# A change to a kernel

A Trainium2 kernel in raw Bass. Each change is traced through the code before it is run; then its result is given, and at the end why.

## The inputs

The reference program's inputs, by name, type and shape:

~~~text
x: float32 [6250, 256]
src: int32 [200000]
dst: int32 [200000]
L0_gnn_W: float32 [3, 256, 256]
L0_gnn_al: float32 [3, 8, 32]
L0_gnn_ar: float32 [3, 8, 32]
L0_gnn_b: float32 [3, 256]
L0_mix_Wq: float32 [256, 256]
L0_mix_Wkv: float32 [512, 256]
L0_mix_Wproj: float32 [256, 256]
L0_mix_bproj: float32 [256]
L0_ffn_gamma: float32 [256]
L0_ffn_beta: float32 [256]
L0_ffn_Wr: float32 [256, 8]
L0_ffn_br: float32 [8]
L0_ffn_W1: float32 [8, 256, 512]
L0_ffn_b1: float32 [8, 512]
L0_ffn_W2: float32 [8, 512, 256]
L0_ffn_b2: float32 [8, 256]
~~~

## The kernel

This version passes the check below. Parts that the changes do not touch are left out, as marked.

~~~python
import numpy as np
import concourse.bass as bass
from concourse import mybir
from contextlib import ExitStack
F32 = mybir.dt.float32
BF16 = mybir.dt.bfloat16
I32 = mybir.dt.int32
U32 = mybir.dt.uint32
U16 = mybir.dt.uint16
ALU = mybir.AluOpType
ACT = mybir.ActivationFunctionType
AX = mybir.AxisListType
P = 128
N = 6250
E = 200000
C = 256
H = 8
D = C // H
LAYERS = 3
NT = -(-N // P)
NP = NT * P
CH = 4
SLOT = CH * P
RING = 4
LISTS = 2 * RING
BATCH = 4
HALF = 2
LEAST = 5
CTL = 11
BLK = P + P // D
THIRD = 21846
CELL = 64
SHIFT = (SLOT // CELL).bit_length() - 1
CELLS = 32
EP = CELLS * CELL * P
NO_NODE = 65535
SLOTS_MAX = EP // SLOT + LISTS
TOTAL_MAX = NT * SLOTS_MAX
ROUNDS = TOTAL_MAX // P + 9
BIG = 4096
EXT = C + 3 * H
MSG = H * (D + 1)
ROW = MSG + 2 * H
UV = 2 * H
PARTS = 3
EXPERTS = 8
HID = 512
HB = HID // P
SLOPE = 0.2
LEAK = 0.01
EPS = 1e-5
R_LOGIT, R_MAX, R_INDEX, R_D, R_T, R_W12, R_W = 0, 8, 16, 24, 28, 32, 40
SAFE = 60.0
LOW = -1e30
K_ID, K_IOTA, K_BASE, K_VALID, K_CELL, K_CINV, K_TRI, K_LAST, K_MASK, K_ONE, K_NODE = (
# ... lines 56 to 58 left out
K_PREV = K_NODE + NT + 1
K_NEXT = K_PREV + NT
K_ALL = K_NEXT + NT
# ... lines 62 to 79 left out
def build(nc, a, out):
    es = ExitStack()
    with es:
        def sb(name, shape, dt=F32):
            return es.enter_context(nc.sbuf_tensor(name, shape, dt))
        def sem(name):
            return es.enter_context(nc.semaphore(name))
        table = [nc.dram_tensor(f"table{l}", (NP, ROW), F32).ap() for l in range(LAYERS)]
        xnT_d = nc.dram_tensor("xnT_d", (NT, P, C), F32).ap()
        qT_d = nc.dram_tensor("qT_d", (NT, P, C), F32).ap()
        ctl_d = nc.dram_tensor("ctl_d", (NT, CTL), I32).ap()
        row_lists = nc.dram_tensor("row_lists", (ROUNDS * P * SLOT * 2,), I32).ap()
        dst_lists = nc.dram_tensor("dst_lists", (ROUNDS * P * SLOT,), U16).ap()
        dst16_d = nc.dram_tensor("dst16_d", (EP,), U16).ap()
        kc = sb("kc", [P, K_ALL])
        ident, iota = kc[:, K_ID:K_IOTA], kc[:, K_IOTA:K_BASE]
        ones = kc[:, K_ONE:K_ONE + P]
        node = kc[:, K_NODE:K_PREV]
        base, valid = kc[:, K_BASE:K_VALID], kc[:, K_VALID:K_CELL]
        res = sb("res", [P, NT, C])
        wext = sb("wext", [P, LAYERS, 2, EXT])
        b_bc = sb("b_bc", [P, LAYERS, C])
        bproj = sb("bproj", [P, C])
        wqT = sb("wqT", [P, 2, C])
        wkvT = sb("wkvT", [P, 2, 2 * C])
        wpT = sb("wpT", [P, 2, C])
        w1 = sb("w1", [P, EXPERTS, 2, HID])
        w2 = sb("w2", [P, EXPERTS, HB, C])
        b1 = sb("b1", [P, EXPERTS * HB])
        b2 = sb("b2", [EXPERTS, C])
        wr = sb("wr", [P, 2, EXPERTS])
        gb = sb("gb", [P, 4])
        br = sb("br", [P, EXPERTS])
        eler = sb("eler", [P, NT, 3 * H])
        uvb = sb("uvb", [P, NT + 1, PARTS, UV], BF16)
        meta = sb("meta", [P, LISTS, CH, 2], I32)
        dstb = sb("dstb", [P, LISTS, SLOT], U16)
        iota_t = sb("iota_t", [P, P])
        gat = sb("gat", [P, RING, CH, ROW])
        dl = sb("dl", [P, CH])
        sel = sb("sel", [P, CH, P])
        selT = sb("selT", [P, SLOT], BF16)
        lg2 = sb("lg2", [P, CH, UV])
        lg = sb("lg", [P, CH, H])
        msg = sb("msg", [P, 2, CH, MSG])
        zb = sb("zb", [P, MSG], BF16)
        ctl = sb("ctl", [1, NT, CTL], I32)
        small = sb("small", [P, 256])
        ismall = sb("ismall", [P, 64], I32)
        bst = sb("bst", [P, 3, 6])
        bag = sb("bag", [P, 3, 2])
        deviate = sb("deviate", [P, 1])[:]
        warm = sb("warm", [P, 2])
        xn = sb("xn", [P, 2, C])
        xT = sb("xT", [P, 2, 2, P])
        hrow = sb("hrow", [P, 2, ROW])
        rec = sb("rec", [P, H])
        region = sb("region", [P, 3584])
        dcell = region[:, 0:CELLS * CELL].bitcast(I32).rearrange("p (a b) -> p a b", b=CELL)
        albc = region[:, 2048:2048 + LAYERS * C].rearrange("p (l c) -> p l c", c=C)
        arbc = region[:, 2816:2816 + LAYERS * C].rearrange("p (l c) -> p l c", c=C)
        d16 = msg[:, 0, :, :].rearrange("p c m -> p (c m)")[:, 0:EP // P // 2].bitcast(U16)
        hit = gat[:, :, :, :].rearrange("p a b c -> p (a b c)")
        kept_rows = hit[:, 0:4 * 2 * SLOT].rearrange("p (j w) -> p j w", j=4)
        list_at = ismall[:, 40:44]
        xnTs = region[:, 0:256].rearrange("p (b n) -> p b n", b=2)
        span_flag = ismall[0:1, 8:9]
        second = msg[:, 1, :, :].rearrange("p c m -> p (c m)")
        mv = second[:, 0:2 * NT].rearrange("p (t w) -> p t w", w=2)
        rstd = second[:, 2 * NT:3 * NT]
        seg = msg[:, 0, :, :].rearrange("p c m -> p (c m)")[:, 0:H * P].rearrange("p (h n) -> p h n", h=H)
        uv = region[:, 256:256 + NT * UV].rearrange("p (t w) -> p t w", w=UV)
        neg = region[:, 256:768]
        epos = region[:, 768:1280]
        kq = region[:, 1280:1792]
        vx = region[:, 1792:1792 + C + 1]
        ctxk = region[:, 2060:2060 + 2 * BLK].rearrange("p (b n) -> p b n", b=2)
        ats = region[:, 2316 + 8:2572 + 8]
        qTs = region[:, 2580:2836].rearrange("p (b n) -> p b n", b=2)
        den = region[:, 2836:2844].rearrange("p (b h) -> p b h", b=2)
        att = region[:, 2844:3100]
        gT = region[:, 0:1024].rearrange("p (s b n) -> p s b n", s=2, b=HB)
        yacc = region[:, 1024:1536].rearrange("p (s c) -> p s c", s=2)
        rt = region[:, 1536:1600]
        wT = region[0:EXPERTS, 1700:1828]
        mi8 = region[:, 1830:1838].bitcast(U32)
        def by_head(x):
            return x.rearrange("p (h d) -> p h d", h=H)
        bank = [es.enter_context(nc.psum_tensor(f"bank{i}", [P, 512], F32)) for i in range(8)]
        acc = bank[0]
        uv_p = bank[2]
        y_psum = (bank[1], bank[7])
        q_psum = bank[1][:, 0:C]
        tp = hp = bank[3]
        ex_p = bank[4][:, 0:CH * H].rearrange("p (c h) -> p c h", h=H)
        turned_p = (bank[6], bank[7]), (bank[0], bank[1])
        first_tp, first_hp = (tp, bank[2]), (bank[4], bank[5])
        bias_p = y_psum[1][:, C:2 * C]
        x_in, k_in, w_in, d_in, late_in, experts_in = map(sem, ("x_in", "k_in", "w_in", "d_in", "late_in", "experts_in"))
        ext_ready, var_ready, std_ready, ctl_ready = map(sem, ("ext_ready", "var_ready", "std_ready", "ctl_ready"))
        step_ready, step_summed = sem("step_ready"), sem("step_summed")
        turn_taken = sem("turn_taken")
        mask_ready, offset_ready, at_written, rows_in, rows_real, rows_turned, rows_whole, rows_kept, lists_kept = map(
            sem, ("mask_ready", "offset_ready", "at_written", "rows_in", "rows_real", "rows_turned", "rows_whole",
                  "rows_kept", "lists_kept"))
        ctl_out, ctl_in, zeros_ready = sem("ctl_out"), sem("ctl_in"), sem("zeros_ready")
        d16_ready, d16_out = sem("d16_ready"), sem("d16_out")
        xn_ready, xn_free, xT_psum, xT_ready = map(sem, ("xn_ready", "xn_free", "xT_psum", "xT_ready"))
        xT_out = [sem("xT_out0"), sem("xT_out1")]
        h_done, hp_free = ([sem(f"{n}{l}") for l in range(LAYERS)] for n in ("h_done", "hp_free"))
        row_out = [[sem(f"row_out{l}_{b}") for b in range(1 if l else 2)] for l in range(LAYERS)]
        (meta_in, list_ready, gathered, selT_ready, uv_ready, logit_ready, ex_ready,
         slot_done, tile_first, tile_last, half_ready, agg_done, acc_free) = (
            [sem(f"{n}{l}") for l in range(LAYERS)] for n in (
                "meta_in", "list_ready", "gathered",
                "selT_ready", "uv_ready", "logit_ready", "ex_ready", "slot_done", "tile_first", "tile_last",
                "half_ready", "agg_done", "acc_free"))
        xo_ready, xoT_psum, xoT_ready = (
            [sem(f"{n}{l}") for l in range(LAYERS - 1)] for n in ("xo_ready", "xoT_psum", "xoT_ready"))
        seg_free, seg_meta, seg_rows, seg_max, seg_turned = (
            [sem(f"{n}{l}") for l in range(LAYERS)] for n in ("seg_free", "seg_meta", "seg_rows", "seg_max", "seg_turned"))
        extremes, extremesT, spread, spread_done, span_ready, uvb_ready = map(
            sem, ("extremes", "extremesT", "spread", "spread_done", "span_ready", "uvb_ready"))
        selT_first = sem("selT_first")
        slot_in = [[sem(f"slot_in{l}_{r}") for r in range(RING)] for l in range(LAYERS)]
        xnT_in, mix_psum, exp_ready, kq_ready, mix_free, q_out, ctx_done, ctx_ready = map(
            sem, ("xnT_in", "mix_psum", "exp_ready", "kq_ready", "mix_free", "q_out",
                  "ctx_done", "ctx_ready"))
        qT_in, at_psum, at_ready, atT_psum, ats_ready, o_psum, o_free = map(
            sem, ("qT_in", "at_psum", "at_ready", "atT_psum", "ats_ready", "o_psum", "o_free"))
        f_var, f_std = sem("f_var"), sem("f_std")
        f_xn, f_tp, f_xT, f_lg, f_d, f_t, f_w, f_wT_p, f_wT, f_h, f_g, f_y, f_yd, f_acc = map(
            sem, ("f_xn", "f_tp", "f_xT", "f_lg", "f_d", "f_t", "f_w", "f_wT_p", "f_wT", "f_h", "f_g",
                  "f_y", "f_yd", "f_acc"))
        f_out = sem("f_out")
        ROWS = [[16 * (NT // 2 + 2), 16 * (NT // 2 + 1)]] + [[16 * (NT + 1), 0]] * (LAYERS - 1)
        LATE = 6
        AHEAD = LISTS
        block = es.enter_context(nc.Block())
        def tile_slots(eng, T, columns=(3, 9)):
            row = ctl[0:1, bass.ds(T, 1), columns[0]:columns[1]].rearrange("a b c -> a (b c)")
            _, values = nc.values_load_multi_w_load_instructions(row, engines=[eng.engine], min_val=0, max_val=TOTAL_MAX)
            return values
        def tile_loads(eng, T):
            row = ctl[0:1, bass.ds(T, 1), 0:5].rearrange("a b c -> a (b c)")
            _, values = nc.values_load_multi_w_load_instructions(row, engines=[eng.engine], min_val=0, max_val=EP - SLOT)
            return values
        def ring_rounds(eng):
            return eng.value_load(ctl[0:1, 0:1, 10:11].rearrange("a b c -> a (b c)"), min_val=NT // LISTS, max_val=TOTAL_MAX // LISTS)
        def exact_asked(eng, l):
            eng.wait_ge(ctl_in, 16)
            eng.wait_ge(span_ready, l + 1)
            return eng.value_load(span_flag, min_val=0, max_val=1)
        @block.sync
        def _(sp):
            sp.dma_start(dcell, a["dst"].rearrange("(p a b) -> p a b", p=P, b=CELL)).then_inc(d_in, 16)
            sp.dma_start(kc[:], a["consts"]).then_inc(k_in, 16)
            for l in range(LAYERS):
                sp.dma_start(wext[:, l, :, 0:C], a["W"][l].rearrange("(k p) c -> p k c", p=P)).then_inc(w_in, 16)
            sp.dma_start(albc, a["al"].rearrange("(a l) c -> a l c", a=1).to_broadcast([P, LAYERS, C])).then_inc(w_in, 16)
            sp.dma_start(arbc, a["ar"].rearrange("(a l) c -> a l c", a=1).to_broadcast([P, LAYERS, C])).then_inc(w_in, 16)
            sp.dma_start(res[:], a["x"].rearrange("(t p) c -> p t c", p=P)).then_inc(x_in, 16)
            for dst, src in ((b_bc[:], a["b"].rearrange("(a l) c -> a l c", a=1).to_broadcast([P, LAYERS, C])),
                             (bproj[:], a["bproj"].rearrange("(a c) -> a c", a=1).to_broadcast([P, C])),
                             (br[:], a["br"].rearrange("(a c) -> a c", a=1).to_broadcast([P, EXPERTS])),
                             (wqT[:], a["wqT"].rearrange("(k p) c -> p k c", p=P)),
                             (wkvT[:], a["wkvT"].rearrange("(k p) c -> p k c", p=P)),
                             (wpT[:], a["wpT"].rearrange("(k p) c -> p k c", p=P))):
                sp.dma_start(dst, src).then_inc(late_in, 16)
            sp.wait_ge(d16_ready, 1)
            sp.dma_start(dst16_d.rearrange("(p e) -> p e", p=P), d16).then_inc(d16_out, 16)
            sp.wait_ge(ctl_ready, 1)
            sp.dma_start(ctl_d, ismall[0:NT, 16:16 + CTL]).then_inc(ctl_out, 16)
            sp.wait_ge(ctl_out, 16)
            sp.dma_start(ctl[:], ctl_d.rearrange("(a t) c -> a t c", a=1)).then_inc(ctl_in, 16)
            def first_store(T, b):
                sp.wait_ge(xT_ready, T + 1)
                sp.dma_start(xnT_d[bass.ds(T, 1), :, :].rearrange("a p c -> (a p) c"),
                             xT[:, b, :, :].rearrange("p a b -> p (a b)")).then_inc(xT_out[b], 16)
                sp.wait_ge(hp_free[0], T + 3)
                sp.dma_start(table[0][bass.ds(T * P, P), :], hrow[:, b, :]).then_inc(row_out[0][b], 16)
            first_store(0, 0)
            with sp.Fori(0, NT // 2) as i:
                first_store(2 * i + 1, 1)
                first_store(2 * i + 2, 0)
            sp.wait_ge(ctl_in, 16)
            sp.wait_ge(d16_out, 16)
            for l in range(LAYERS):
                def edges_of(g, start, first):
                    return nc.s_assert_within(start + (g - first) * SLOT, 0, EP - SLOT,
                                              skip_runtime_bounds_check_because="a tile's slots end inside the padding")
                with sp.If(exact_asked(sp, l) > 0), sp.Fori(0, NT) as T:
                    start, _, last, shift, first = tile_loads(sp, T)
                    with sp.Fori(first, last + 1) as g:
                        sp.wait_ge(seg_free[l], g + shift)
                        sp.sem_inc(turn_taken, 1)
                        sp.dma_start(meta[:, 0, :, :].rearrange("p c w -> p (c w)"),
                                     a["edges"][bass.ds(2 * edges_of(g, start, first), SLOT * 2)].rearrange("(p f) -> p f", p=P)
                                     ).then_inc(seg_meta[l], 16)
                turned_lists = row_lists.rearrange("(r p k f) -> r p k f", p=P, k=P // BATCH, f=BATCH * CH * 2)
                def load_batch(b):
                    half = (b % 2) * BATCH
                    sp.dma_start(meta[:, bass.ds(half, BATCH), :, :].rearrange("p s c w -> p (s c w)"),
                                 turned_lists[bass.ds(b // (P // BATCH), 1), :, bass.ds(b % (P // BATCH), 1), :].rearrange("r p k f -> p (r k f)")
                                 ).then_inc(meta_in[l], 16)
                    sp.dma_start(dstb[:, bass.ds(half, BATCH), :].rearrange("p s e -> p (s e)"),
                                 dst_lists[bass.ds(b * (BATCH * SLOT), BATCH * SLOT)].rearrange("(a e) -> a e", a=1).to_broadcast([P, BATCH * SLOT])
                                 ).then_inc(meta_in[l], 16)
                if l == 0:
                    sp.wait_ge(lists_kept, 1)
                    rounds = ring_rounds(sp)
                sp.wait_ge(slot_done[l], BATCH - 1)
                load_batch(0)
                sp.wait_ge(meta_in[l], 32)
                sp.sem_inc(list_ready[l], BATCH - 1)
                if l == 0:
                    load_batch(1)
                    sp.wait_ge(meta_in[l], 64)
                    sp.sem_inc(list_ready[l], BATCH)
                    for dst, src in ((w1[:, :, :, :], a["W1"].rearrange("e (k p) h -> p e k h", p=P)),
                                     (w2[:, :, :, :], a["W2"].rearrange("e (k p) c -> p e k c", p=P)),
                                     (b1[:], a["b1"]), (b2[:], a["b2"]), (gb[:], a["gb"]),
                                     (wr[:], a["Wr"].rearrange("(k p) c -> p k c", p=P))):
                        sp.dma_start(dst, src).then_inc(experts_in, 16)
                with sp.Fori(2 if l == 0 else 1, LISTS // BATCH * rounds + 1) as b:
                    sp.wait_ge(slot_done[l], BATCH * b + (BATCH - 1))
                    sp.sem_inc(turn_taken, 1)
                    load_batch(b)
                    sp.wait_ge(meta_in[l], 32 * b + 32)
                    sp.sem_inc(list_ready[l], BATCH)
            sp.wait_ge(f_out, 16 * (NT + 2))
        @block.gpsimd
        def _(pool):
            pool.memset(zb[:], 0.0).then_inc(zeros_ready, 1)
            pool.memset(hrow[:], 1.0).then_inc(zeros_ready, 1)
            pool.wait_ge(ctl_in, 16)
            rounds = ring_rounds(pool)
            pool.wait_ge(d16_out, 16)
            def fetch_lists(i, j):
                at = bass.IndirectOffsetOnAxis(list_at[:, j:j + 1].bitcast(U32), 0)
                pool.wait_ge(at_written, pool.snap(4 * i + (j + 1)))
                pool.sem_inc(turn_taken, 1)
                pool.indirect_dma_start(kept_rows[:, j, :].bitcast(I32), None, a["edges"].rearrange("(s w) -> s w", w=2 * SLOT), at).then_inc(rows_in, 16)
                pool.indirect_dma_start(dstb[:, j, :], None, dst16_d.rearrange("(s w) -> s w", w=SLOT), at).then_inc(rows_in, 16)
            def keep_destinations(i, j):
                pool.dma_start(dst_lists[bass.ds((4 * i + j) * (P * SLOT), P * SLOT)].rearrange("(p w) -> p w", p=P), dstb[:, j, :]).then_inc(rows_kept, 16)
            def keep_rows(i, j):
                pool.wait_ge(rows_whole, pool.snap(4 * i + (j + 3)))
                pool.sem_inc(turn_taken, 1)
                pool.dma_start(row_lists[bass.ds((4 * i + j) * (P * SLOT * 2), P * SLOT * 2)].rearrange("(p w) -> p w", p=P),
                               kept_rows[:, j, :].bitcast(I32)).then_inc(rows_kept, 16)
            with pool.Fori(0, (rounds + 65) // 64) as i:
                for j in range(4):
                    fetch_lists(i, j)
                pool.wait_ge(rows_in, pool.snap(128 * i + 128))
                for j in range(4):
                    keep_destinations(i, j)
                for j in range(4):
                    keep_rows(i, j)
                pool.wait_ge(rows_kept, pool.snap(128 * i + 128))
                pool.sem_inc(turn_taken, 1)
            pool.sem_inc(lists_kept, 1)
            for l in range(LAYERS):
                def gather_row(m, r, c, s_done):
                    pool.indirect_dma_start(gat[:, r, c, :], None, table[l],
                                            bass.IndirectOffsetOnAxis(meta[:, m, c, 0:1].bitcast(U32), 0)
                                            ).then_inc(s_done, 16)
                def announce(r, turn):
                    pool.wait_ge(slot_in[l][r], 16 * CH * turn)
                    pool.sem_inc(gathered[l], 1)
                for b in range(len(row_out[l])):
                    if ROWS[l][b]:
                        pool.wait_ge(row_out[l][b], ROWS[l][b])
                with pool.If(exact_asked(pool, l) > 0), pool.Fori(0, NT) as T:
                    shift, first, _, _, last, _ = tile_slots(pool, T)
                    with pool.Fori(first, last + 1) as g:
                        pool.wait_ge(seg_meta[l], 16 * (g + shift))
                        pool.sem_inc(turn_taken, 1)
                        for c in range(CH):
                            gather_row(0, 0, c, seg_rows[l])
                pool.wait_ge(list_ready[l], 1)
                pool.wait_ge(slot_done[l], AHEAD)
                for c in range(CH):
                    gather_row(1, 1, c, slot_in[l][1])
                with pool.Fori(0, rounds) as i:
                    for j in range(LISTS):
                        m, before, r = (j + 2) % LISTS, (j + 1) % RING, (j + 2) % RING
                        if m % BATCH == 0:
                            pool.wait_ge(list_ready[l], LISTS * i + j + 2)
                            pool.sem_inc(turn_taken, 1)
                        pool.wait_ge(slot_done[l], LISTS * i + (j + 2 + AHEAD - RING))
                        pool.sem_inc(turn_taken, 1)
                        for c in range(CH):
# ... lines 373 to 377 left out
        def _(act):
            def row_copy(T, b, l, turn, psum):
                act.wait_ge(row_out[l][b], 16 * turn)
                act.wait_ge(h_done[l], T + 1)
                act.activation(by_head(hrow[:, b, 0:MSG])[:, :, 0:D], psum[:, 0:C].rearrange("p (h d) -> p h d", h=H), ACT.Copy)
                act.activation(hrow[:, b, MSG:ROW], psum[:, C:C + UV], ACT.Copy)
                act.activation(eler[:, bass.ds(T, 1), :].rearrange("p a c -> p (a c)"), psum[:, C:EXT], ACT.Copy).then_inc(hp_free[l], 1)
            for b in range(2):
# ... lines 386 to 389 left out
            def deviations(T, count, turn):
                act.wait_ge(var_ready, turn)
                act.activation(rstd[:, bass.ds(T, count)], rstd[:, bass.ds(T, count)], ACT.Sqrt).then_inc(std_ready, 1)
            deviations(0, 3, 1)
            def first_copy(T, b, turn):
                act.wait_ge(xT_out[b], 16 * turn)
                act.wait_ge(xT_psum, T + 1)
                act.activation(xT[:, b, :, :].rearrange("p a b -> p (a b)"), first_tp[b][:, 0:C], ACT.Copy).then_inc(xT_ready, 1)
            first_copy(0, 0, 1)
            def first_pair(i):
                first_copy(2 * i + 1, 1, i + 1)
                row_copy(2 * i, 0, 0, i + 1, first_hp[0])
                first_copy(2 * i + 2, 0, i + 2)
                row_copy(2 * i + 1, 1, 0, i + 1, first_hp[1])
# ... lines 404 to 410 left out
            def deviation(T):
                act.wait_ge(f_var, T + 1)
                act.activation(deviate, deviate, ACT.Sqrt).then_inc(f_std, 1)
            def gelu(T, e):
                act.wait_ge(f_h, EXPERTS * T + e + 1)
                for k in range(HB):
                    last = act.activation(gT[:, e % 2, k, :], bank[5 + e % 2][:, k * P:(k + 1) * P], ACT.Gelu,
                                          bias=b1[:, e * HB + k:e * HB + k + 1])
                last.then_inc(f_g, 1)
            def to_features(T):
                act.wait_ge(f_tp, T + 1)
                for c in range(2):
                    act.activation(xT[:, 0, c, :], tp[:, c * P:(c + 1) * P], ACT.Identity,
                                   bias=gb[:, 2 + c:3 + c], scale=gb[:, c:c + 1]).then_inc(f_xT, 1)
            def router_tanh(T):
                act.wait_ge(f_d, T + 1)
                act.activation(rt[:, R_T:R_T + 1], rt[:, R_D:R_D + 1], ACT.Tanh, scale=0.5).then_inc(f_t, 1)
            def weights_copy(T):
                act.wait_ge(f_wT_p, T + 1)
                act.activation(wT, hp[0:EXPERTS, P:2 * P], ACT.Copy).then_inc(f_wT, 1)
            def store_tile(T):
                act.wait_ge(f_acc, T + 1)
                act.wait_ge(f_out, 16 * (T + 2))
                act.dma_start(out[bass.ds(T * P, P), :], yacc[:, bass.ds(T % 2, 1), :].rearrange("p a c -> p (a c)")
                              ).then_inc(f_out, 16)
# ... lines 436 to 442 left out
                def warm_exp():
                    act.drain()
                    act.activation(warm[:, 1:2], warm[:, 0:1], ACT.Exp)
                def weigh(n):
                    act.wait_ge(logit_ready[l], n)
                    act.activation(ex_p, lg[:], ACT.Exp).then_inc(ex_ready[l], 1)
                def turned(T):
                    act.wait_ge(xoT_psum[l], T + 1)
                    act.activation(xT[:, 0, :, :].rearrange("p a b -> p (a b)"), tp[:, 0:C], ACT.Copy).then_inc(xoT_ready[l], 1)
                def next_rows(T):
                    row_copy(T, 0, l + 1, T + 1, hp)
                    act.drain()
                    act.dma_start(table[l + 1][bass.ds(T * P, P), :], hrow[:, 0, :]).then_inc(row_out[l + 1][0], 16)
# ... lines 456 to 471 left out
                def store_queries(T):
                    act.wait_ge(kq_ready, T + 1)
                    act.dma_start(qT_d[bass.ds(T, 1), :, :].rearrange("a p c -> (a p) c"), kq[:, C:2 * C]).then_inc(q_out, 16)
# ... lines 475 to 524 left out
                def last_tile(T, expert, following, done):
                    pairs(T, lambda part: experts(part, expert, following, done, True))
                def load_input(T):
                    act.dma_start(xnTs.rearrange("p b n -> p (b n)"),
                                  xnT_d[bass.ds(T, 1), :, :].rearrange("a p c -> (a p) c")).then_inc(xnT_in, 16)
                def load_queries(T):
                    act.dma_start(qTs.rearrange("p b n -> p (b n)"),
                                  qT_d[bass.ds(T, 1), :, :].rearrange("a p c -> (a p) c")).then_inc(qT_in, 16)
# ... lines 533 to 566 left out
        def _(dve):
            dve_v = nc.vector
            def res_tile(T):
                return res[:, bass.ds(T, 1), :].rearrange("p a c -> p (a c)")
# ... lines 571 to 578 left out
            NC = NT * CELLS
            h1 = hit[:, 0:NC].rearrange("p (t c) -> p t c", t=NT)
            h2 = hit[:, NC:2 * NC].rearrange("p (t c) -> p t c", t=NT)
            cells = [P, NT, CELLS]
            dve_v.tensor_tensor(h1, lo.unsqueeze(1).to_broadcast(cells), top.unsqueeze(2).to_broadcast(cells), ALU.is_le)
# ... lines 584 to 671 left out
            dve.wait_ge(w_in, 16 * (LAYERS + 2))
            hv = hit[:, 0:LAYERS * 2 * C].rearrange("p (l k c) -> p l k c", l=LAYERS, k=2)
            hr = hit[:, 0:LAYERS * 2 * C].rearrange("p (l h d) -> p l h d", l=LAYERS * 2, h=H)
            wflat = wext[:, :, :, :].rearrange("p l k c -> p (l k) c")
            for src, at in ((albc, C), (arbc, C + UV)):
                for l in range(LAYERS):
                    dve_v.tensor_tensor(hv[:, l], wext[:, l, :, 0:C], src[:, l:l + 1, :].to_broadcast([P, 2, C]), ALU.mult)
                dve.drain()
                dve_v.tensor_reduce(wflat[:, :, at:at + H], hr, AX.X, ALU.add)
                dve.drain()
            dve_v.tensor_scalar(wflat[:, :, C + H:C + UV], wflat[:, :, C:C + H], SLOPE, None, ALU.mult).then_inc(ext_ready, 1)
            dve.sem_inc(rows_whole, 2)
            dve.wait_ge(ctl_in, 16)
# ... lines 685 to 712 left out
            def real_rows(j):
                dve_v.tensor_copy(kept_rows[:, j, :], kept_rows[:, j, :].bitcast(I32)).then_inc(rows_real, 1)
            def whole_rows(i, j):
                dve.wait_ge(rows_turned, dve.snap(4 * i + (j + 1)))
                dve.sem_inc(turn_taken, 1)
                for half in range(2):
                    last = dve_v.tensor_copy(kept_rows[:, j, :].bitcast(I32).rearrange("p (s f) -> p f s", f=2 * CH)[:, half * CH:(half + 1) * CH, :],
                                             turned_p[j % 2][half][:].rearrange("p (f s) -> p f s", f=CH))
                last.then_inc(rows_whole, 1)
            with dve.Fori(0, groups) as i:
# ... lines 723 to 731 left out
            def stats(T, count):
                for j in range(count):
                    dve_v.bn_stats(bst[:, j, :], res_tile(T + j))
                dve.drain()
                for j in range(count):
                    dve_v.bn_aggr(bag[:, j, :], bst[:, j, :])
                dve.drain()
                dve_v.tensor_copy(mv[:, bass.ds(T, count), :], bag[:, 0:count, :])
                dve_v.tensor_scalar(rstd[:, bass.ds(T, count)], bag[:, 0:count, 1], EPS, None, ALU.add).then_inc(var_ready, 1)
            def inverse(T, count, turn):
                dve.wait_ge(std_ready, turn)
                dve.sem_inc(turn_taken, 1)
                dve_v.reciprocal(rstd[:, bass.ds(T, count)], rstd[:, bass.ds(T, count)])
                dve.drain()
            def first(T, b):
                dve.wait_ge(xn_free, T + 1)
                dve_v.tensor_scalar(xn[:, b, :], res_tile(T), mv[:, bass.ds(T, 1), 0:1].rearrange("p a b -> p (a b)"),
                                    rstd[:, bass.ds(T, 1)], ALU.subtract, ALU.mult).then_inc(xn_ready, 1)
# ... lines 750 to 760 left out
            def normalise(T):
                dve.wait_ge(f_std, T + 1)
                dve_v.reciprocal(deviate, deviate)
                dve.drain()
                dve_v.tensor_scalar(xn[:, 1, :], res_tile(T), bag[:, 0, 0:1], deviate, ALU.subtract, ALU.mult).then_inc(f_xn, 1)
# ... lines 766 to 788 left out
            def out_tile(T):
                return yacc[:, bass.ds(T % 2, 1), :].rearrange("p a c -> p (a c)")
            def gather_expert(T, e):
                dve.wait_ge(f_y, EXPERTS * T + e + 1)
                if e == 0:
                    dve.wait_ge(f_out, 16 * (T + 1))
                dve_v.scalar_tensor_tensor(out_tile(T), y_psum[e % 2][:, 0:C], rt[:, R_W + e:R_W + e + 1],
                                           res_tile(T) if e == 0 else out_tile(T), ALU.mult, ALU.add).then_inc(f_yd, 1)
                dve.drain()
            def finish_tile(T):
                dve.wait_ge(f_y, EXPERTS * T + EXPERTS)
                dve_v.tensor_tensor(out_tile(T), out_tile(T), bias_p, ALU.add)
                dve.drain()
                gather_expert(T, EXPERTS - 1)
                dve.sem_inc(f_acc, 1)
# ... lines 804 to 806 left out
                if part == 1 and T is not None:
                    weights(T)
                    gather_expert(T, 0)
                    gather_expert(T, 1)
                if part == 2:
                    if following is not None:
                        normalise(following)
                    if T is not None:
                        gather_expert(T, 2)
                        gather_expert(T, 3)
                if part == 3 and T is not None:
                    gather_expert(T, 4)
                    gather_expert(T, 5)
                if part == 4 and T is not None:
                    gather_expert(T, 6)
            def exact_maxima(l):
                dve.sem_inc(seg_free[l], 1)
                with dve.If(exact_asked(dve, l) > 0), dve.Fori(0, NT) as T:
                    shift, first, _, _, last, _ = tile_slots(dve, T)
                    dve_v.memset(seg, LOW)
                    with dve.Fori(first, last + 1) as g:
                        dve.wait_ge(seg_rows[l], 16 * CH * (g + shift))
                        dve_v.tensor_scalar(dl[:], meta[:, 0, :, 1:2].rearrange("p c w -> p (c w)"),
                                            base[:, bass.ds(T, 1)], None, ALU.subtract)
                        dve.drain()
                        for c in range(CH):
                            dve_v.tensor_scalar(sel[:, c, :], iota, dl[:, c:c + 1], LOW, ALU.not_equal, ALU.mult)
                        dve.drain()
                        for c in range(CH):
                            for h in range(H):
                                dve_v.scalar_tensor_tensor(seg[:, h, :], sel[:, c, :], gat[:, 0, c, MSG + h:MSG + h + 1],
                                                           seg[:, h, :], ALU.add, ALU.max)
                            dve.drain()
                        dve.sem_inc(seg_free[l], 1)
                    dve.sem_inc(seg_max[l], 1)
                    dve.wait_ge(seg_turned[l], T + 1)
                    for b in range(2):
                        dve_v.tensor_reduce(small[:, 96 + b * H // 2:96 + (b + 1) * H // 2],
                                            bank[6 + b][:, :].rearrange("p (h e) -> p h e", h=H // 2), AX.X, ALU.max)
                    dve.drain()
                    dve_v.tensor_copy(uv[:, bass.ds(T, 1), 0:H].rearrange("p a h -> p (a h)"), small[:, 96:96 + H])
                    dve.drain()
            def reference_logits(l):
                ext = eler[:, :, :].rearrange("p t c -> p c t")
                dve_v.tensor_reduce(small[:, 0:H], ext[:, 0:H, :], AX.X, ALU.max)
                dve_v.tensor_reduce(small[:, H:2 * H], ext[:, 0:H, :], AX.X, ALU.min)
                dve.drain()
                dve_v.tensor_scalar(small[:, H:2 * H], small[:, H:2 * H], -1.0, None, ALU.mult)
                dve.drain()
                dve.sem_inc(extremes, 1)
                dve.wait_ge(extremesT, l + 1)
                dve_v.tensor_reduce(small[0:2 * H, 16:17], tp[0:2 * H, 0:P], AX.X, ALU.max)
                dve.drain()
                dve_v.tensor_scalar(small[0:2 * H, 32:48], ident[0:2 * H, 0:2 * H], small[0:2 * H, 16:17], None, ALU.mult)
                dve.drain()
                dve.sem_inc(spread, 1)
                dve.wait_ge(spread_done, l + 1)
                dve_v.tensor_copy(small[:, 64:80], tp[:, 0:2 * H])
                dve.drain()
                dve_v.tensor_tensor(small[:, 80:80 + H], small[:, 64:64 + H], small[:, 64 + H:80], ALU.add)
                dve_v.tensor_copy(uv[:, :, 0:H], small[:, 64:64 + H].unsqueeze(1).to_broadcast([P, NT, H]))
                dve.drain()
                dve_v.tensor_reduce(small[:, 88:89], small[:, 80:80 + H], AX.X, ALU.max)
                dve.drain()
                dve_v.tensor_scalar(span_flag, small[0:1, 88:89], SAFE, None, ALU.is_gt).then_inc(span_ready, 1)
                exact_maxima(l)
                er = eler[:, :, 2 * H:3 * H]
                u, v = uv[:, :, 0:H], uv[:, :, H:UV]
                hb = [P, NT, H]
                dve_v.tensor_tensor(u, u, er, ALU.add)
                dve.drain()
                dve_v.tensor_scalar(v, u, SLOPE, None, ALU.mult)
                dve.drain()
                c = hit[:, 0:NT * H].rearrange("p (t h) -> p t h", h=H)
                dve_v.tensor_tensor(c, u, v, ALU.max)
                dve.drain()
                dve_v.tensor_tensor(u, er, c, ALU.subtract)
                dve_v.tensor_scalar(v, er, SLOPE, None, ALU.mult)
                dve.drain()
                dve_v.tensor_tensor(v, v, c, ALU.subtract)
                dve.drain()
                flat = uv[:, :, :]
                rest = hit[:, 1024:1024 + NT * UV].rearrange("p (t c) -> p t c", c=UV)
                part = [uvb[:, 0:NT, i, :] for i in range(PARTS)]
                dve_v.tensor_copy(part[0], flat)
                dve.drain()
                dve_v.tensor_tensor(rest, flat, part[0], ALU.subtract)
                dve.drain()
                dve_v.tensor_copy(part[1], rest)
                dve.drain()
                dve_v.tensor_tensor(rest, rest, part[1], ALU.subtract)
                dve.drain()
                dve_v.tensor_copy(part[2], rest).then_inc(uvb_ready, 1)
            dve_v.memset(uvb[:, NT, :, :], 0.0)
            for l in range(LAYERS):
                dve.wait_ge(hp_free[l], NT + (2 if l == 0 else 1))
                if l == 0:
                    dve.wait_ge(lists_kept, 1)
                reference_logits(l)
                dve.drain()
                dve.sem_inc(slot_done[l], AHEAD)
                dve.sem_inc(selT_ready[l], AHEAD)
                dve.sem_inc(half_ready[l], AHEAD)
                dve.sem_inc(agg_done[l], 3)
                dve.sem_inc(acc_free[l], 1)
                dve.wait_ge(ctl_in, 16)
                if l == 1:
                    dve.sem_inc(o_free, 1)
                if l == 0:
                    dve.wait_ge(late_in, 16 * LATE)
                    dve_v.tensor_tensor(b_bc[:, 2, :], b_bc[:, 2, :], bproj[:], ALU.add)
                def selectT(g, T, done):
                    dve.wait_ge(list_ready[l], g)
                    dve_v.tensor_scalar(selT[:], dstb[:, bass.ds(g % LISTS, 1), :].rearrange("p a e -> p (a e)"),
                                        node[:, bass.ds(T, 1)], None, ALU.is_equal).then_inc(done, 1)
                selectT(1, 0, selT_first)
                def rows_of(g):
                    return gat[:, bass.ds(g % RING, 1), :, :].rearrange("p a c w -> p (a c) w")
                def logits(T, g, n, g_next, T_next, opening=False):
                    dve.wait_ge(uv_ready[l], n)
                    if l + 1 < LAYERS:
                        uv_e = uv_p[:, 0:CH * UV].rearrange("p (c w) -> p c w", w=UV)
                    else:
                        uv_e = lg2[:]
                        dve_v.tensor_reduce(uv_e, uv_p[:, 0:CH * PARTS * UV].rearrange("p (c k w) -> p c w k", k=PARTS, w=UV), AX.X, ALU.add)
                        dve.drain()
                    dve.wait_ge(gathered[l], g)
                    dve_v.tensor_tensor(lg2[:], rows_of(g)[:, :, MSG:ROW], uv_e, ALU.add)
                    dve.drain()
                    if opening:
                        dve_v.tensor_scalar(iota_t[:], iota, base[:, bass.ds(T, 1)], None, ALU.add)
                    dve_v.tensor_tensor(lg[:], lg2[:, :, 0:H], lg2[:, :, H:UV], ALU.max).then_inc(logit_ready[l], 1)
                    selectT(g_next, T_next, selT_ready[l])
                def messages(g, n):
                    dve.wait_ge(ex_ready[l], n)
                    dve_v.scalar_tensor_tensor(
                        msg[:, bass.ds(n % 2, 1), :, :].rearrange("p a c (h d) -> p (a c) h d", h=H),
                        ex_p.unsqueeze(3).to_broadcast([P, CH, H, D + 1]), 1.0,
                        rows_of(g)[:, :, 0:MSG].rearrange("p c (h d) -> p c h d", h=H), ALU.min, ALU.mult)
                def select(g, n, done):
                    for half, ready in enumerate((half_ready[l], done)):
                        at = half * HALF
                        dve.wait_ge(agg_done[l], dve.snap(2 * n + half))
                        dve_v.tensor_tensor(sel[:, at:at + HALF, :], iota_t[:].unsqueeze(1).to_broadcast([P, HALF, P]),
                                            meta[:, bass.ds(g % LISTS, 1), at:at + HALF, 1:2].rearrange("p a c w -> p (a c) w").to_broadcast([P, HALF, P]),
                                            ALU.is_equal).then_inc(ready, 1)
                xo = xn[:, 0, :]
                def divide(T, n_next):
                    dve.wait_ge(agg_done[l], dve.snap(2 * n_next + 1))
                    dve_v.tensor_scalar(rec[:], by_head(acc[:, 0:MSG])[:, :, D], 1e-37, None, ALU.max)
                    dve.drain()
                    dve_v.reciprocal(rec[:], rec[:])
                    dve.drain()
                    dve_v.tensor_tensor(by_head(xo), by_head(acc[:, 0:MSG])[:, :, 0:D],
                                        rec[:].unsqueeze(2).to_broadcast([P, H, D]), ALU.mult).then_inc(acc_free[l], 1)
                def activate(T):
                    dve.drain()
                    dve_v.tensor_tensor(xo, xo, b_bc[:, l, :], ALU.add)
                    dve.drain()
                    if l + 1 < LAYERS:
                        dve_v.scalar_tensor_tensor(xo, xo, LEAK, xo, ALU.mult, ALU.max).then_inc(xo_ready[l], 1)
                    else:
                        dve_v.tensor_tensor(res_tile(T), res_tile(T), xo, ALU.add)
                        dve.drain()
                        dve_v.bn_stats(bst[:, 0, :], res_tile(T))
                        dve.drain()
                        dve_v.bn_aggr(bag[:, 0, :], bst[:, 0, :])
                        dve.drain()
                        dve_v.tensor_scalar(deviate, bag[:, 0, 1:2], 1.0 + EPS, EPS * EPS, ALU.mult, ALU.add).then_inc(f_var, 1)
                def pairs(T, previous, after):
                    shift, first = tile_slots(dve, T, (3, 5))
                    n_first = dve.snap(first + shift)
                    logits(T, first, n_first, first + 1, T, True)
                    messages(first, n_first)
                    if l + 1 < LAYERS:
                        end1, end2, last, g_next, unshared = tile_slots(dve, T, (5, 10))
                    if previous is not None:
                        divide(previous, n_first)
                    select(first, n_first, tile_first[l])
                    if l + 1 == LAYERS:
                        end1, end2, last, g_next, unshared = tile_slots(dve, T, (5, 10))
                    if previous is not None:
# ... lines 989 to 993 left out
                        with dve.Fori(unshared, first + 2):
                            dve.sem_inc(slot_done[l], 1)
                    else:
                        dve.drain()
                        dve.sem_inc(slot_done[l], 1)
                    after(0)
                    for part, (begin, end) in enumerate(((first + 1, end1), (end1, end2), (end2, last))):
                        with dve.Fori(begin, end) as g:
                            n = dve.snap(g + shift)
                            logits(T, g, n, g + 1, T)
                            messages(g, n)
                            select(g, n, slot_done[l])
                        after(1 + part)
                    n_last = dve.snap(last + shift)
# ... lines 1008 to 1011 left out
                def attend(T):
                    at_p = bank[5][:, 0:2 * BLK].rearrange("p (b n) -> p b n", b=2)
                    dve.wait_ge(at_psum, T + 1)
                    dve_v.tensor_scalar(den, at_p[:, :, P:BLK], 1e-6, None, ALU.max)
                    dve.drain()
                    dve_v.reciprocal(den, den)
                    dve.drain()
                    dve_v.tensor_tensor(att.rearrange("p (b h d) -> p b h d", b=2, d=D), at_p[:, :, 0:P].rearrange("p b (h d) -> p b h d", d=D),
                                        den.unsqueeze(3).to_broadcast([P, 2, P // D, D]), ALU.mult).then_inc(at_ready, 1)
                def attended(T):
                    dve.wait_ge(o_psum, T + 1)
                    dve_v.tensor_tensor(res_tile(T), res_tile(T), bank[6][:, 0:C], ALU.add).then_inc(o_free, 1)
# ... lines 1024 to 1049 left out
                    def last_tile(T, expert, following, done):
                        def after(part):
                            if part == 0 and done is not None:
                                finish_tile(done)
                            experts(part, expert, following)
                            if part == 1 and following is not None:
                                activate(following)
                        pairs(T, following, after)
# ... lines 1058 to 1081 left out
        def _(pe):
# ... lines 1083 to 1110 left out
            def project(T, l, b, hp, s_before=None):
                pe.wait_ge(hp_free[l], T + 1)
                for k in range(2):
                    last = pe.matmul(hp[:, 0:EXT], xT[:, b, k, :], wext[:, l, k, :], start=(k == 0), stop=(k == 1))
                    if k == 0 and s_before is not None:
                        last.then_inc(s_before, 1)
                last.then_inc(h_done[l], 1)
            def turn_tile(src, s_done, tp=tp):
                pe.transpose(tp[:, 0:P], src[:, 0:P], ident)
                pe.transpose(tp[:, P:2 * P], src[:, P:C], ident).then_inc(s_done, 1)
            def first(T, b):
                pe.wait_ge(xn_ready, T + 2)
                turn_tile(xn[:, 1 - b, :], xT_psum, first_tp[1 - b])
                pe.wait_ge(xT_ready, T + 1)
                project(T, 0, b, first_hp[b], xn_free)
# ... lines 1126 to 1132 left out
            def zeros(dst, start, stop):
                return pe.matmul(dst, zb[:, 0:P], zb[:, 0:dst.shape[1]], start=start, stop=stop)
            def turn_next(T):
                pe.wait_ge(f_xn, T + 1)
                turn_tile(xn[:, 1, :], f_tp)
            def route(T):
                pe.wait_ge(f_xT, 2 * (T + 1))
                for c in range(2):
                    last = pe.matmul(hp[:, 0:EXPERTS], xT[:, 0, c, :], wr[:, c, :], start=(c == 0), stop=(c == 1))
                last.then_inc(f_lg, 1)
            def turn_weights(T):
                pe.wait_ge(f_w, T + 1)
                pe.matmul(hp[0:EXPERTS, P:2 * P], rt[:, R_W:R_W + EXPERTS], ident, start=True, stop=True).then_inc(f_wT_p, 1)
            def up(e):
                for k in range(HB):
                    for c in range(2):
                        last = pe.matmul(bank[5 + e % 2][:, k * P:(k + 1) * P], w1[:, e, c, k * P:(k + 1) * P],
                                         xT[:, 0, c, :], start=(c == 0), stop=(c == 1))
                last.then_inc(f_h, 1)
            def down(T, e):
                pe.wait_ge(f_g, EXPERTS * T + e + 1)
                pe.wait_ge(f_yd, EXPERTS * T + e + 1)
                if e + 1 == EXPERTS:
                    pe.wait_ge(f_wT, T + 1)
                    pe.matmul(bias_p, wT, b2[:], start=True, stop=True)
                for k in range(HB):
                    last = pe.matmul(y_psum[e % 2][:, 0:C], gT[:, e % 2, k, :], w2[:, e, k, :],
                                     start=(k == 0), stop=(k == HB - 1))
                last.then_inc(f_y, 1)
            def begin_experts(T):
                route(T)
                up(0)
                up(1)
                down(T, 0)
# ... lines 1167 to 1185 left out
            for l in range(LAYERS):
# ... lines 1187 to 1190 left out
                def prepare(T):
                    for c in range(CH):
                        if l + 1 < LAYERS:
                            for k in range(PARTS):
                                last = pe.matmul(uv_p[:, c * UV:(c + 1) * UV], selT[:, c * P:(c + 1) * P],
                                                 uvb[:, bass.ds(T, 1), k, :].rearrange("p a w -> p (a w)"), start=(k == 0), stop=(k + 1 == PARTS))
                        else:
                            last = pe.matmul(uv_p[:, c * PARTS * UV:(c + 1) * PARTS * UV], selT[:, c * P:(c + 1) * P],
                                             uvb[:, bass.ds(T, 1), :, :].rearrange("p a k w -> p (a k w)"), start=True, stop=True)
                    last.then_inc(uv_ready[l], 1)
                def prepare_next(m, T):
                    pe.wait_ge(selT_ready[l], m)
                    prepare(T)
# ... lines 1204 to 1216 left out
                def aggregate(m, whole, count, opens=False, closes=False):
                    for half, (ready, at_least) in enumerate(((half_ready[l], m), (whole, count))):
                        pe.wait_ge(ready, at_least)
                        for c in range(half * HALF, half * HALF + HALF):
                            last = pe.matmul(acc[:, 0:MSG], sel[:, c, :], msg[:, bass.ds(m % 2, 1), c, :].rearrange("p a m -> p (a m)"),
                                             start=opens and c == 0, stop=closes and c + 1 == CH)
                        last.then_inc(agg_done[l], 1)
                def pairs(T, after, opening=None):
                    shift, first = tile_slots(pe, T, (3, 5))
                    m0 = pe.snap(first + AHEAD)
                    n0 = pe.snap(m0 + shift)
                    if opening is not None:
                        begin_experts(opening)
                    prepare_next(n0, T)
                    m1, m2, m3 = (pe.snap(v + AHEAD) for v in tile_slots(pe, T, (5, 8)))
                    pe.wait_ge(acc_free[l], T + 1)
                    aggregate(n0, tile_first[l], T + 1, opens=True)
                    after(0)
                    for part, (begin, end) in enumerate(((m0 + 1, m1), (m1, m2), (m2, m3))):
                        with pe.Fori(begin, end) as m:
                            n = pe.snap(m + shift)
                            prepare_next(n, T)
                            aggregate(n, slot_done[l], m)
                        after(1 + part)
                    n3 = pe.snap(m3 + shift)
# ... lines 1242 to 1244 left out
                def turn_last(T):
                    pe.wait_ge(xo_ready[l], T + 1)
                    pe.wait_ge(hp_free[l + 1], T + 1)
                    turn_tile(xn[:, 0, :], xoT_psum[l])
                def add_context(T):
                    pe.wait_ge(kq_ready, T + 1)
                    for b in range(2):
                        last = pe.matmul(bank[6 + b][:, 0:C + 1], kq[:, b * P:(b + 1) * P], vx, start=False, stop=False)
                    last.then_inc(mix_free, 1)
                def project_last(T):
                    pe.wait_ge(xoT_ready[l], T + 1)
                    project(T, l + 1, 0, hp)
# ... lines 1257 to 1301 left out
                    def last_tile(T, expert, following):
                        pairs(T, lambda part: experts(part, expert, following), expert)
# ... lines 1304 to 1317 left out
def kernel(**inputs):
# ... lines 1319 to 1337 left out
    for name, array in named.items():
        arrays[f"in_{name}"] = np.ascontiguousarray(array)
        aps[name] = nc.dram_tensor(f"in_{name}", array.shape, mybir.dt.from_np(array.dtype), kind="ExternalInput").ap()
    out = nc.dram_tensor("out_x", (NP, C), F32, kind="ExternalOutput").ap()
# ... lines 1342 to 1346 left out
~~~

## The check

Each version is built for the chip and then run in the instruction-level simulator with its race detector on. The run must end, and the outputs must be finite and agree with the reference within bounds. A version can fail by a data race, a semaphore race, a deadlock, NaN or inf, wrong values, a read of memory that it has not written, or a refusal by the build. The simulator fills memory that was never written with NaN and refuses most reads of bytes that still belong to an earlier tile.

## Change 1, to the kernel above

~~~diff
--- before.py
+++ after.py
@@ -144,6 +144,7 @@
         list_at = ismall[:, 40:44]
         xnTs = region[:, 0:256].rearrange("p (b n) -> p b n", b=2)
         span_flag = ismall[0:1, 8:9]
+        scratch = msg[:, :, :, :].rearrange("p b c m -> p (b c m)")
         second = msg[:, 1, :, :].rearrange("p c m -> p (c m)")
         mv = second[:, 0:2 * NT].rearrange("p (t w) -> p t w", w=2)
         rstd = second[:, 2 * NT:3 * NT]
@@ -277,22 +278,29 @@
                                      a["edges"][bass.ds(2 * edges_of(g, start, first), SLOT * 2)].rearrange("(p f) -> p f", p=P)
                                      ).then_inc(seg_meta[l], 16)
                 turned_lists = row_lists.rearrange("(r p k f) -> r p k f", p=P, k=P // BATCH, f=BATCH * CH * 2)
-                def load_batch(b):
+                def load_rows(b):
                     half = (b % 2) * BATCH
                     sp.dma_start(meta[:, bass.ds(half, BATCH), :, :].rearrange("p s c w -> p (s c w)"),
                                  turned_lists[bass.ds(b // (P // BATCH), 1), :, bass.ds(b % (P // BATCH), 1), :].rearrange("r p k f -> p (r k f)")
                                  ).then_inc(meta_in[l], 16)
+                def load_destinations(b):
+                    half = (b % 2) * BATCH
                     sp.dma_start(dstb[:, bass.ds(half, BATCH), :].rearrange("p s e -> p (s e)"),
                                  dst_lists[bass.ds(b * (BATCH * SLOT), BATCH * SLOT)].rearrange("(a e) -> a e", a=1).to_broadcast([P, BATCH * SLOT])
                                  ).then_inc(meta_in[l], 16)
+                def load_batch(b):
+                    load_rows(b)
+                    load_destinations(b)
                 if l == 0:
                     sp.wait_ge(lists_kept, 1)
                     rounds = ring_rounds(sp)
                 sp.wait_ge(slot_done[l], BATCH - 1)
-                load_batch(0)
-                sp.wait_ge(meta_in[l], 32)
+                load_rows(0)
+                sp.wait_ge(meta_in[l], 16)
                 sp.sem_inc(list_ready[l], BATCH - 1)
+                load_destinations(0)
                 if l == 0:
+                    sp.wait_ge(meta_in[l], 32)
                     load_batch(1)
                     sp.wait_ge(meta_in[l], 64)
                     sp.sem_inc(list_ready[l], BATCH)
@@ -870,6 +878,8 @@
                 dve.drain()
                 dve_v.tensor_scalar(span_flag, small[0:1, 88:89], SAFE, None, ALU.is_gt).then_inc(span_ready, 1)
                 exact_maxima(l)
+                dve.drain()
+                dve.sem_inc(slot_done[l], AHEAD)
                 er = eler[:, :, 2 * H:3 * H]
                 u, v = uv[:, :, 0:H], uv[:, :, H:UV]
                 hb = [P, NT, H]
@@ -877,7 +887,7 @@
                 dve.drain()
                 dve_v.tensor_scalar(v, u, SLOPE, None, ALU.mult)
                 dve.drain()
-                c = hit[:, 0:NT * H].rearrange("p (t h) -> p t h", h=H)
+                c = scratch[:, 0:NT * H].rearrange("p (t h) -> p t h", h=H)
                 dve_v.tensor_tensor(c, u, v, ALU.max)
                 dve.drain()
                 dve_v.tensor_tensor(u, er, c, ALU.subtract)
@@ -886,7 +896,7 @@
                 dve_v.tensor_tensor(v, v, c, ALU.subtract)
                 dve.drain()
                 flat = uv[:, :, :]
-                rest = hit[:, 1024:1024 + NT * UV].rearrange("p (t c) -> p t c", c=UV)
+                rest = scratch[:, 1024:1024 + NT * UV].rearrange("p (t c) -> p t c", c=UV)
                 part = [uvb[:, 0:NT, i, :] for i in range(PARTS)]
                 dve_v.tensor_copy(part[0], flat)
                 dve.drain()
@@ -904,7 +914,6 @@
                     dve.wait_ge(lists_kept, 1)
                 reference_logits(l)
                 dve.drain()
-                dve.sem_inc(slot_done[l], AHEAD)
                 dve.sem_inc(selT_ready[l], AHEAD)
                 dve.sem_inc(half_ready[l], AHEAD)
                 dve.sem_inc(agg_done[l], 3)
@@ -919,6 +928,7 @@
                     dve.wait_ge(list_ready[l], g)
                     dve_v.tensor_scalar(selT[:], dstb[:, bass.ds(g % LISTS, 1), :].rearrange("p a e -> p (a e)"),
                                         node[:, bass.ds(T, 1)], None, ALU.is_equal).then_inc(done, 1)
+                dve.wait_ge(meta_in[l], 32)
                 selectT(1, 0, selT_first)
                 def rows_of(g):
                     return gat[:, bass.ds(g % RING, 1), :, :].rearrange("p a c w -> p (a c) w")
~~~

### Trace

1. Diff by hunk.
 - `scratch`: a flat view of `msg`, 2*CH*MSG fp32 per partition.
 - `load_batch` is split into `load_rows` (writes `meta`) and `load_destinations` (writes `dstb`). Each adds 16 to `meta_in[l]`.
 - Batch 0: rows, wait 16, `list_ready` +3, then destinations. Only `l == 0` then waits for 32.
 - `reference_logits`: after `exact_maxima`, a drain and `slot_done[l]` +8.
 - `c` and `rest` move from `hit` (the `gat` buffer) to `scratch`.
 - The `slot_done` +8 after `reference_logits` is removed.
 - DVE gains `dve.wait_ge(meta_in[l], 32)` before `selectT(1, 0, selT_first)`.

2. Size of `scratch`. MSG = 8*33 = 264, so the view has 2*4*264 = 2112 columns. `c` takes NT*H = 49*8 = 392. `rest` takes columns 1024 to 1024+784 = 1808. Both fit and do not overlap. No memory is added, and all operands are fp32 SBUF or the bf16 `uvb` slices as before.

3. Other tenants of `msg`. At layer 0, `d16` lies in half 0 and leaves by a DMA on `d16_out`. Pool waits `d16_out` before its list loop and later raises `lists_kept`, and DVE waits `lists_kept` before `reference_logits(0)`. `mv` and `rstd` lie at columns 1056 to 1203, under `rest`. They feed `first`, whose tiles are complete once `hp_free[0]` reaches NT+2, which DVE also waits for. Closed for layer 0.

4. `seg` in half 0 is read by PE when the exact path runs. DVE passes `dve.wait_ge(seg_turned[l], T + 1)` for every tile, and the added drain follows. The semaphore's PE line is left out, but DVE already relies on it when it refills `seg` for the next tile. For layers 1 and 2, does PE still read messages of the previous layer? DVE waits `hp_free[l]` at NT+1, and the last row copy behind it needs the projection of the last tile. That needs `xo`, made in `divide`, which waits `agg_done`. The last aggregation is therefore over before `c` is written. Later, `messages` writes `msg` on DVE after the drain that follows `reference_logits`. The move holds.

5. Early `slot_done` +8 and the gathers. Pool waits `list_ready` at 1 and `slot_done` at 8, then fills `gat` ring slot 1. In the loop j=0 waits 6, j=1 waits 7, j=2 waits 8 and j=3 waits 9. So slots 1, 2, 3 and 0 may fill while DVE finishes the logits. Does DVE still touch `gat` then? `c` and `rest` have left it, and the exact path's reads of `gat[:, 0, ...]` precede the drain. `kept_rows` was finished by `lists_kept`. Nothing in the rest of `reference_logits` names `hit`. The early release is sound for `gat`.

6. The same release and `meta`. SP's exact loop writes `meta[:, 0]`, and DVE's exact reads of it end before the drain. Pool's exact gathers from it have ended too, since DVE waited `seg_rows`. SP then passes `slot_done` at 3 and writes `meta` slots 0 to 3. Ordered.

7. What does `list_ready` = 3 now mean? Only rows are in. Pool reads only `meta`, so its wait is served. DVE's `selectT` reads `dstb[:, g % LISTS]` after `list_ready` at g. For g = 1, 2 and 3 it depends on the new wait, `meta_in[l]` at 32, because `list_ready` no longer covers `load_destinations(0)`. The question is whether 32 proves those destinations.

8. Layer 0 by hand. Rows(0) gives 16; SP waits 16, adds 3, issues destinations(0) and waits 32. Only rows(0) and destinations(0) exist before that point, so 32 can only be their sum. `load_batch(1)` is issued afterwards and raises the count to 64. DVE's wait for 32 is proof at layer 0.

9. Layer 1 by hand. SP passes `slot_done[1]` >= 3. The value is already 8, because the only opening increment is the single +8. Rows(0) is issued, and SP waits 16, so `meta_in[1]` = 16. SP adds 3 to `list_ready[1]` and issues destinations(0). The `if l == 0:` block is skipped, and so is its `sp.wait_ge(meta_in[l], 32)`. The Fori starts at b = 1 with `sp.wait_ge(slot_done[l], BATCH * b + (BATCH - 1))`, which is 7. The value 8 meets it at once. `load_batch(1)` then issues rows(1) and destinations(1), each adding 16 to the same `meta_in[1]`, with destinations(0) still in flight.

10. Can DVE's 32 come from the wrong DMA? From 16, rows(1) alone brings the count to 32, and engine increments of all three DMAs can mix. The DMA page of the Trainium skill states that two DMAs in flight sharing one semaphore can let a wait pass before the first has landed, and that completion is not FIFO per issuing engine. Issuing both on SP therefore does not order their completion. The next SP wait, `32 * b + 32` = 64, covers all four but comes after the mixing, and DVE does not wait for 64.

11. Is there another line that holds DVE back? `selectT(1, ...)` also waits `list_ready[1]` >= 1, met by the 3 raised before destinations(0) was issued. `late_in`, `ctl_in` and the drains concern other buffers. So nothing orders the write of `dstb` slots 0 to 3 with the read of slot 1. Layer 2 is the same. DVE has the rest of `reference_logits` to run, so the data may well have landed in the simulated timing; the missing order stands on every schedule.

12. Was this hole in the old code? There SP waited 32 before `list_ready` +3 and before `load_batch(1)`, and DVE never waited on `meta_in`. Within batch 1, two DMAs share the count, but the wait for 64 needs both in full. The defect is new.

13. Deadlock check. SP needs `slot_done` at 3, raised before DVE waits on `meta_in`. At layer 0 SP also needs `lists_kept`, which Pool raises without DVE's logits. `meta_in` reaches 32 in each layer, and no cycle appears. Left-out pieces of `pairs` and `find_lists` are not guessed at.

14. Forecast. The `scratch` move and the early gathers close. The fault met first should be the wait for `meta_in[1]` >= 32, which increments of destinations(0), rows(1) and destinations(1) can all meet: a semaphore race. The unordered `dstb` access at layer 1 is its consequence and the second candidate. Wrong values are only possible on an unlucky schedule.

Verdict before the run: it fails with a semaphore race (chance of passing: 6 in 100).

### Result

The version failed with a semaphore race.

~~~text
SemaphoreRace: DVE (I-4836) waits for semaphore $144 meta_in1 >= 32, which can be met by SP (I-405) (incremented it to 16), SP (I-408) (incremented it to 32) and also by SP (I-405) (incremented it to 16), SP (I-453) (incremented it to 64): on hardware the wait may pass after either.
~~~

## Trying a fix

Steps 9 and 10 found this fault. In the message, `I-405` and `I-408` are likely `load_rows(0)` and `load_destinations(0)` of layer 1; `I-453`, which reaches 64, is likely a transfer of `load_batch(1)`. DVE's `meta_in1 >= 32` needs SP to wait for 32 first.

~~~diff
--- before.py
+++ after.py
@@ -300,6 +300,6 @@
                 sp.sem_inc(list_ready[l], BATCH - 1)
                 load_destinations(0)
+                sp.wait_ge(meta_in[l], 32)
                 if l == 0:
-                    sp.wait_ge(meta_in[l], 32)
                     load_batch(1)
                     sp.wait_ge(meta_in[l], 64)
~~~

SP now waits for 32 in every layer, so each increment of `load_batch(1)` is ordered after the two that DVE counts. The early rows release stays, and the batch 0 transfers need nothing behind this wait, so no deadlock appears. `list_ready` still reaches 7 only after 64. The remaining risk is a second fault in the early gathers or the `scratch` move, which the first may have hidden; the printed users of `gat` and `msg` look ordered. Chance of passing: 90 in 100.

The patched version passed the check.

The run confirms that the moved wait clears the reported race and shows no second fault; the patched version was not run on a chip. It cures the fault: SP reaches 32 from batch 0 alone before it issues batch 1. It gives up the overlap of `load_destinations(0)` with `load_batch(1)` at layers 1 and 2, and keeps the early rows. No run tested the early gathers or the `scratch` move alone.

## Why change 1 failed

The rule comes from the message and the Trainium skill's DMA page: a wait on a count that DMAs in flight share proves a transfer only if the other DMAs' increments cannot make up that count, and the issuing engine's queue does not order completion. The fault could matter on a chip too: `selectT` could read `dstb` slot 1 before its destinations land. Whether this happens on a chip was not run. The earlier kernel waited for 32 before raising `list_ready`.

The trace in hindsight. The forecast was right. Steps 9 and 10 decided it. Step 8's layer 0 argument is right by the code, and the message names only `meta_in1`. The second fault named, the unordered `dstb` read, has the same root; the patched version does not have it. The pass shows that the `scratch` move and the early gathers, together with the moved wait, satisfy the checker, and settles nothing about the chip. Step 4 rested partly on left-out PE lines for `seg_turned`, as it said.

To carry over. When a consumer starts waiting directly on a DMA semaphore, check in every layer or branch that no later DMA on that semaphore can be issued before the awaited count has been reached; here the guarding wait sat only under `if l == 0:`.
